# A change to a kernel

A Trainium2 kernel in raw Bass. Each change is traced through the code before it is run; then its result is given, and at the end why.

## The inputs

From the reference program:

~~~python
kernel_name = 'mk_flamingo_gated_d1_seqx_r8_4a3878'
~~~

The reference program's inputs, by name, type and shape:

~~~text
x: float32 [16, 128, 128]
ctx_1024: float32 [16, 128, 128]
g_xattn: float32 [1]
g_ffn: float32 [1]
L0_xattn_Wq: float32 [128, 128]
L0_xattn_bq: float32 [128]
L0_xattn_Wk: float32 [128, 128]
L0_xattn_bk: float32 [128]
L0_xattn_Wv: float32 [128, 128]
L0_xattn_bv: float32 [128]
L0_xattn_Wo: float32 [128, 128]
L0_xattn_bo: float32 [128]
L0_ffn_gate_w: float32 [128, 8]
L0_ffn_gate_b: float32 [8]
L0_ffn_w1: float32 [8, 128, 512]
L0_ffn_b1: float32 [8, 512]
L0_ffn_w2: float32 [8, 512, 128]
L0_ffn_b2: float32 [8, 128]
~~~

## The kernel

This version passes the check below. Parts that the changes do not touch are left out, as marked.

~~~python
import numpy as np
import concourse.bass as bass
from concourse import mybir
from contextlib import ExitStack
SEQS, QLEN, D = 16, 128, 128
HEADS, HD = 16, 8
EXPERTS, HID = 8, 512
TOKENS = SEQS * QLEN
P = 128
CHUNK = 4
CT = CHUNK * QLEN
CHUNKS = SEQS // CHUNK
# ... lines 13 to 20 left out
VZ = 2 * VW
# ... lines 22 to 24 left out
XW = D + EXPERTS
RW = 144
SCALE_AT, SHIFT_AT, TOKEN_AT = XW, XW + 1, XW + 2
WROW = HID + HC * D + HC
WARM = 10
EPS = 1e-5
GROUP = CHUNK
# ... lines 32 to 34 left out
FIRST_PACK = (("wk", D), ("bk", 1), ("wq", D), ("bq", 1), ("ident", P), ("bv", 1))
VALUE_PACK = (("wv", D),)
LATE_PACK = (("wo", D), ("wog", EXPERTS), ("gate_w", EXPERTS), ("centre", P), ("wo_rows", D), ("bo_col", 1),
# ... lines 38 to 40 left out
ROW_PACK = (("bo", D), ("bog", EXPERTS), ("gate_b", EXPERTS), ("gates", 2))
TERM_PARTS = {"q": (0, 1, 2, 0, 1, 0), "k": (0, 0, 0, 1, 1, 2)}
def build(nc, io):
# ... lines 44 to 48 left out
    with ExitStack() as ctx:
        def sb(name, shape, dt=fp32):
            return ctx.enter_context(nc.sbuf_tensor(name, shape, dt))
        def sem(name):
            return ctx.enter_context(nc.semaphore(name))
# ... lines 54 to 62 left out
        wk, bk, wq, bq, ident, bv = (field("first", FIRST_PACK, n) for n, _ in FIRST_PACK)
        wv = field("value", VALUE_PACK, "wv")
        wox = field("late", LATE_PACK, "wo", XW)
        (_, wog, gate_w, centre, wo_rows, bo_col, expert_no, region, upto, tiles_no, token_no, row_no, spare) = (
            field("late", LATE_PACK, n) for n, _ in LATE_PACK)
        upto = upto.rearrange("p (e f) -> p e f", e=EXPERTS)
        identb, before = (field("half", HALF_PACK, n) for n, _ in HALF_PACK)
        box = field("row", ROW_PACK, "bo", XW)
# ... lines 71 to 76 stand in the diff
        x = sb("x", [P, SEQS, XW])
        routed = sb("routed", [P, SEQS, RW])
        ctxT = sb("ctxT", [P, TOKENS])
        stats = sb("stats", [P, SEQS, 6])
        mv = sb("mv", [P, SEQS, 2])
        veps, shift, rstd, power, std = (sb(n, [P, SEQS]) for n in ("veps", "shift", "rstd", "power", "std"))
        stats2 = sb("stats2", [P, SEQS, 6])
        mv2 = sb("mv2", [P, SEQS, 2])
        veps2, rstd2 = sb("veps2", [P, SEQS]), sb("rstd2", [P, SEQS])
        xn = [sb(f"xn{u}", [P, CHUNK, D]) for u in range(RING)]
# ... lines 87 to 95 left out
        probs = [sb(f"probs{u}", [P, HALVES, 2, CHUNK, P]) for u in range(2)]
# ... lines 97 to 99 left out
        headsT = sb("headsT", [P, P])
# ... lines 101 to 119 left out
        R, LOADS = 6, 12
# ... lines 121 to 130 left out
        scaled = [take(D, "q") for u in range(R)]
        rowsT = [take(P, "q") for u in range(R)]
        hidT = [take(HC * P, "k").rearrange("p (c t) -> p c t", c=HC) for u in range(R)]
        result = [take(D, "k") for t in range(TILES)]
        pairs = [ctx.enter_context(nc.psum_tensor(f"pair{i}", [P, 2 * CT], fp32)) for i in range(3)]
        act_bank, dve_bank = (ctx.enter_context(nc.psum_tensor(f"bank{i}", [P, CT], fp32)) for i in (6, 7))
        bank = [pair[:, k * CT:(k + 1) * CT] for pair in pairs for k in range(2)]
# ... lines 138 to 142 left out
        projected = dve_bank[:, 256:256 + XW]
        gate_x = dve_bank[:, 392:392 + CHUNK * EXPERTS]
        ranks = dve_bank[:, 424:424 + (GROUP + 1) * EXPERTS].rearrange("p (t e) -> p t e", e=EXPERTS)
        s_first, s_wv, s_row, s_half, s_late, s_b2 = (
            sem(f"{n}_loaded") for n in ("first_pack", "value_pack", "row_pack", "half_pack", "late_pack", "b2_rows"))
        s_xin = [sem(f"x_{c}_loaded") for c in range(CHUNKS)]
        s_cin = [sem(f"ctx_{c}_loaded") for c in range(CHUNKS)]
        s_slots = [sem(f"other_slots_{c}_filled") for c in range(CHUNKS)]
        s_clear = {n: sem(f"{n}_stack_cleared") for n in "kq"}
        s_ones, s_vzero, s_azero = sem("ones_ready"), sem("v_columns_ready"), sem("act_bank_cleared")
        s_gates, s_spare = sem("gates_ready"), sem("spare_stored")
        s_veps, s_rstd, s_shift1 = sem("variance_plus_eps_ready"), sem("rstd_ready"), sem("row_shift_and_std_ready")
        s_xn = {e: sem(f"xn_ready_by_{e}") for e in ("act", "dve", "pool")}
        s_xt, s_xtc = sem("xn_transposed"), sem("xnT_ready")
        s_proj, s_high, s_rest, s_mid, s_low = (
            {n: sem(f"{n}_{what}") for n in "kq"} for what in ("projected", "high_ready", "rest_ready", "middle_ready", "low_ready"))
        s_stack = {n: [sem(f"{n}_stack_{c}_filled") for c in range(CHUNKS)] for n in "kq"}
# ... lines 160 to 166 stand in the diff
        s_s2, s_exp, s_pv, s_ot, s_ott = (sem(n) for n in (
            "shifted_halves_ready", "probs_halves_ready", "pv_done", "pv_evacuated", "pv_transposed"))
        s_rs, s_norm, s_ht, s_htc, s_wo, s_x1 = (sem(n) for n in (
            "sums_inverted", "heads_normalised", "heads_transposed", "headsT_ready", "output_projected", "x1_ready"))
        s_st2, s_ag2, s_veps2, s_rstd2 = (sem(n) for n in ("x1_stats_ready", "x1_moments_ready", "x1_veps_ready", "x1_rstd_ready"))
        s_shift, s_gexp, s_oh, s_rank, s_routed = (sem(n) for n in (
            "gate_logits_shifted", "gate_exp_ready", "choice_ready", "ranks_ready", "row_places_ready"))
        s_scat, s_scat_last = sem("first_rows_scattered"), sem("last_rows_scattered")
        s_base = sem("next_group_bases_ready")
        s_token = sem("tokens_found")
        s_again = sem("rows_read_again_marked")
        s_taba, s_tabb = sem("early_table_ready"), sem("late_table_ready")
        s_tile = [sem(f"tile_loaded_{u}") for u in range(LOADS)]
        s_out = sem("results_stored")
        s_wexp, s_b2g, s_w1 = sem("expert_weights_loaded"), sem("b2_gated"), sem("w1_in_place")
        s_z, s_tt, s_ttc, s_up, s_ra, s_rv, s_down, s_xb2, s_res = (sem(n) for n in (
            "rows_scaled", "rows_transposed", "rowsT_ready", "hidden_ready", "relu_by_act", "relu_by_dve",
            "expert_out_ready", "rows_with_b2_ready", "result_ready"))
        class Order:
            def __init__(self, eng, s):
                self.eng, self.sem, self.n, self.at = eng, s, 0, {}
            def after(self, ins):
                self.mark(ins, None)
                self.eng.wait_ge(self.sem, self.n)
            def mark(self, ins, what):
                self.n += 1
                ins.then_inc(self.sem, 1)
                self.at[what] = self.n
            def need(self, what):
                self.eng.wait_ge(self.sem, self.at[what])
        def wait(eng, s, value):
            if value > 0:
                eng.wait_ge(s, value)
        def chunk(c):
            return slice(c * CHUNK, (c + 1) * CHUNK)
        def tok(u):
            return slice(u * QLEN, (u + 1) * QLEN)
        def seq_of(n):
            return n // CHUNK, tok(n % CHUNK)
        ALL_STACK = 16 * TERMS
        LAG_MT, LAG_S2, LAG_PV, LAG_HT = 1, 3, 4, 5
        ACT_ROWS = 2
        FRONT_K, FRONT_Q, FRONT_G = {2: 2, 6: 3}, {3: 2, 7: 3}, {4: 2, 8: 3}
        ROUTE, PLACE = {9: 0, 13: 1}, {11: 0}
        def items(n):
            return [n - lag if 0 <= n - lag < SEQS else None for lag in (0, LAG_MT, LAG_S2, LAG_PV, LAG_HT)]
# ... lines 213 to 233 left out
        late_turned, late_projected = bank[2 * spare_pair], bank[2 * spare_pair + 1][:, 0:XW]
# ... lines 235 to 245 left out
        def group(g):
            return slice(g * GROUP, (g + 1) * GROUP)
        def out_place(t):
            if t < EARLY - 1:
                return bank[6][:, t * D:(t + 1) * D]
            return bank[5 + (t - EARLY + 1) % 2][:, 0:D]
        block = ctx.enter_context(nc.Block())
        @block.sync
        def _(sp):
            def load_x(c):
                sp.dma_start(x[:, chunk(c), 0:D], io["x"][:, chunk(c), :]).then_inc(s_xin[c], 16)
# ... lines 257 to 289 left out
            def padding():
                sp.dma_start(b2g[:, :, :].rearrange("p e d -> p (e d)"), io["b2"].to_broadcast([P, EXPERTS * D])).then_inc(s_b2, 16)
# ... lines 292 to 307 left out
            def load_tile(t):
                first = sp.value_load(tab[0:1, TILES + t:TILES + t + 1], min_val=0, max_val=EXPERTS * CAP)
                wait(sp, s_z, t - LOADS + 1)
# ... lines 311 to 322 left out
        def _(pool):
            order = Order(pool, s_pool)
            G = nc.gpsimd
            order.after(G.memset(power[:, :], -0.5))
            G.memset(kst[:, 0].rearrange("p g t -> p (g t)").bitcast(fp32), 0.0).then_inc(s_clear["k"], 1)
            G.memset(vall[:, :, :, VW:VZ + VW], 0.0)
            G.memset(vall[:, :, :, VZ + VW + HD:2 * VZ], 1.0)
            G.memset(vall[:, :, :, HD:VW], 1.0).then_inc(s_vzero, 1)
            def powers(c):
                pool.wait_ge(s_veps, c + 1)
                G.tensor_tensor(rstd[:, chunk(c)], veps[:, chunk(c)], power[:, chunk(c)], ALU.pow).then_inc(s_rstd, 1)
                pool.wait_ge(s_rstd, c + 1)
                order.after(G.tensor_tensor(shift[:, chunk(c)], mv[:, chunk(c), 0], rstd[:, chunk(c)], ALU.mult))
                order.after(G.tensor_scalar(shift[:, chunk(c)], shift[:, chunk(c)], -1.0, 0.0, ALU.mult, ALU.add))
                G.tensor_tensor(std[:, chunk(c)], veps[:, chunk(c)], rstd[:, chunk(c)], ALU.mult).then_inc(s_shift1, 1)
            def normalise(c):
                wait(pool, s_xt, c - RING + 1)
                for b in range(CHUNK):
                    at = c * CHUNK + b
                    ins = G.tensor_scalar(xn[c % RING][:, b, :], x[:, at, 0:D], rstd[:, at:at + 1], shift[:, at:at + 1],
                                          ALU.mult, ALU.add)
                ins.then_inc(s_xn["pool"], 1)
            def lower_parts(n, c):
                pool.wait_ge(s_rest[n], c + 1)
                if c >= RING:
                    pool.wait_ge(s_stack[n][c - RING], ALL_STACK)
                order.after(G.tensor_copy(part[n][c % RING][:, 1, :], rest[n][c % RING][:, :]))
                G.tensor_tensor(part[n][c % RING][:, 2, :], rest[n][c % RING][:, :], part[n][c % RING][:, 1, :], ALU.subtract)\
                 .then_inc(s_low[n], 1)
            def add_bias(c):
# ... lines 353 to 358 stand in the diff
                 .then_inc(s_xb, 1)
            def powers2(g, of=None):
                of = of or group(g)
                pool.wait_ge(s_veps2, g + 1)
                G.tensor_tensor(rstd2[:, of], veps2[:, of], power[:, of], ALU.pow).then_inc(s_rstd2, 1)
            def scatter(seqs):
                for t in seqs:
                    pool.wait_ge(s_routed, t // GROUP + 1)
                    pool.indirect_dma_start(rows_dram, bass.IndirectOffsetOnAxis(ap=rowpos[:, t:t + 1], axis=0),
                                            routed[:, t, :], None).then_inc(s_scat if t < SEQS - GROUP else s_scat_last, 16)
            def split_max(n):
                pool.wait_ge(s_mx, HALVES * (n + 1))
                wait(pool, s_mt, n - 1)
                order.after(G.tensor_copy(nmax[n % 2][:, :, 0, :], smax[n % 2][:, :, :]))
                G.tensor_tensor(nmax[n % 2][:, :, 1, :], smax[n % 2][:, :, :], nmax[n % 2][:, :, 0, :], ALU.subtract)\
                 .then_inc(s_nm, 1)
            def gate_b2():
                pool.wait_ge(s_b2, 16)
                G.tensor_scalar(b2g[:, :, :].rearrange("p e d -> p (e d)"), b2g[:, :, :].rearrange("p e d -> p (e d)"),
                                gates[:, 1:2], 0.0, ALU.mult, ALU.add).then_inc(s_b2g, 1)
# ... lines 379 to 424 left out
            def find_tokens(t):
# ... lines 426 to 428 left out
                G.tensor_tensor(token[:, t:t + 1], rows[t][:, TOKEN_AT:TOKEN_AT + 1].bitcast(i32), again[:, t:t + 1], ALU.add)\
# ... lines 430 to 439 left out
        def _(act):
            A = nc.scalar.activation
# ... lines 442 to 444 left out
            A(junk[:, :], onesb[:, 0:1], ACT.Exp)
# ... lines 446 to 450 left out
            def high(n, c):
# ... lines 452 to 454 left out
                A(part[n][c % RING][:, 0, :], front_bank(n, c), ACT.Identity, bias=bk if n == "k" else bq)\
                    .then_inc(s_high[n], 1)
            def middle(n):
                act.wait_ge(s_rest[n], 1)
                A(part[n][0][:, 1, :], rest[n][0][:, :], ACT.Copy).then_inc(s_mid[n], 1)
            def turn_out(c):
                act.wait_ge(s_xt, c + 1)
                wait(act, s_xg, c - RING + 1)
                A(xnT[c % RING][:, :], turned_bank(c), ACT.Copy).then_inc(s_xtc, 1)
            def values(c):
                act.wait_ge(s_v, c + 1)
                for r in range(2):
                    at = r * (VZ + VW)
                    ins = A(vall[:, chunk(c), :, at:at + HD].rearrange("p b j d -> p (b j) d"),
                            value_bank(c).rearrange("p (m r d) -> p m r d", r=2, d=HD)[:, :, r, :], ACT.Copy)
# ... lines 470 to 473 left out
            A(xn[0][:, 3, :], x[:, 3, 0:D], ACT.Identity, bias=shift[:, 3:4], scale=rstd[:, 3:4]).then_inc(s_xn["act"], 1)
# ... lines 475 to 482 left out
            A(gates[:, :], gate_in, ACT.Tanh).then_inc(s_gates, 1)
# ... lines 484 to 488 left out
            A(act_bank[:, :].rearrange("p (k d) -> p k d", d=P), spare[:, 0:P].unsqueeze(1).to_broadcast([P, CHUNK, P]), ACT.Copy)\
                .then_inc(s_azero, 1)
            def exponent(s, t):
                if t == 0:
                    wait(act, s_pv, s - 1)
                act.wait_ge(s_s2, HALVES * s + t + 1)
                A(probs[s % 2][:, t].rearrange("p h g q -> p (h g q)"), pairs[home["shifted", s, t]][:, :], ACT.Exp,
                  scale=HD ** -0.5).then_inc(s_exp, 1)
            def gate_exp(g):
                act.wait_ge(s_shift, g + 1)
                A(escore[:, group(g), :], shifted[:, group(g), :], ACT.Exp).then_inc(s_gexp, 1)
            def copy_max(m, turned=max_turned):
                wait(act, s_mrow[m % 4], 16 * (m // 4))
                if m >= 2:
                    act.wait_ge(s_mrow[(m - 2) % 4], 16 * ((m - 2) // 4 + 1))
                A(nmaxT[m % 2][:, :], turned, ACT.Copy).then_inc(s_mtc, 1)
            def copy_sums(v, out=pv_out):
# ... lines 506 to 513 stand in the diff
                    exponent(s, 0)
                if v is not None:
                    act.wait_ge(s_pv, v + 1)
                if m is not None:
                    act.wait_ge(s_mt, m + 1)
                if h is not None:
                    act.wait_ge(s_ht, h + 1)
                if v is not None:
                    copy_sums(v)
                if h is not None:
# ... lines 524 to 529 stand in the diff
                    act.dma_start(qst[6:P:32, c, :, u], nmaxT[m % 2][:, :]).then_inc(s_mrow[m % 4], 16)
                if n - 1 in ROUTE:
                    gate_exp(ROUTE[n - 1])
                if s is not None:
                    exponent(s, 1)
                if n in FRONT_K:
                    high("k", FRONT_K[n])
                    turn_out(FRONT_K[n])
                if n in FRONT_Q:
                    high("q", FRONT_Q[n])
                    values(FRONT_Q[n])
            exponent(13, 0)
            act.wait_ge(s_ht, 12)
# ... lines 543 to 551 stand in the diff
            act.wait_ge(s_ht, 13)
            copy_heads(12, late_heads)
# ... lines 554 to 559 stand in the diff
            act.wait_ge(s_ht, 14)
# ... lines 561 to 570 stand in the diff
            def scale_rows(t):
                act.wait_ge(s_tile[t % LOADS], 16 * (t // LOADS + 1))
                wait(act, s_tt, t - R + 1)
                A(scaled[t % R], rows[t][:, 0:D], ACT.Identity, bias=rows[t][:, SHIFT_AT:SHIFT_AT + 1],
                  scale=rows[t][:, SCALE_AT:SCALE_AT + 1]).then_inc(s_z, 1)
            def turn_rows(t):
                act.wait_ge(s_tt, t + 1)
                wait(act, s_up, t - R + 1)
                A(rowsT[t % R], bank[0][:, 0:P], ACT.Copy).then_inc(s_ttc, 1)
            def relu(t):
                act.wait_ge(s_up, t + 1)
                wait(act, s_down, t - R + 1)
                for c in range(HC if t < EARLY else HC - 1):
                    ins = A(hidT[t % R][:, c, :], bank[1 + t % 2][:, c * P:(c + 1) * P], ACT.Relu,
                            bias=w1cur[t % R][:, HID + c:HID + c + 1])
# ... lines 586 to 603 left out
        def _(dve):
            order = Order(dve, s_chain)
# ... lines 606 to 613 left out
            V.memset(routed[:, :, SCALE_AT:RW], 0.0)
            def first_stats(c):
                dve.wait_ge(s_xin[c], 16)
                for b in range(c * CHUNK, (c + 1) * CHUNK):
                    ins = V.bn_stats(stats[:, b, :], x[:, b, 0:D])
                order.after(ins)
                for b in range(c * CHUNK, (c + 1) * CHUNK):
                    ins = V.bn_aggr(mv[:, b, :], stats[:, b, :])
                order.after(ins)
                V.tensor_scalar(veps[:, chunk(c)], mv[:, chunk(c), 1], EPS, None, ALU.add).then_inc(s_veps, 1)
            def take_rest(n, c):
                dve.wait_ge(s_high[n], c + 1)
                wait(dve, s_low[n], c - RING + 1)
                V.scalar_tensor_tensor(out=rest[n][c % RING][:, :], in0=front_bank(n, c), scalar=bk if n == "k" else bq,
                                       in1=part[n][c % RING][:, 0, :], op0=ALU.add, op1=ALU.subtract).then_inc(s_rest[n], 1)
# ... lines 629 to 631 left out
            def x_gate(c, where):
                V.tensor_tensor(x[:, chunk(c), D:XW], where.rearrange("p (t e) -> p t e", e=EXPERTS),
                                std[:, chunk(c)].unsqueeze(2).to_broadcast([P, CHUNK, EXPERTS]), ALU.mult).then_inc(s_xg, 1)
            first_stats(0)
            dve.wait_ge(s_rstd, 1)
            for b in range(CHUNK - 1):
                ins = V.tensor_scalar(xn[0][:, b, :], x[:, b, 0:D], mv[:, b, 0:1], rstd[:, b:b + 1], ALU.subtract, ALU.mult)
# ... lines 639 to 649 left out
            V.tensor_copy(routed[:, :, TOKEN_AT].bitcast(i32), token_no.bitcast(i32))
            first_stats(3)
            take_rest("q", 1)
            def first_gates():
# ... lines 654 to 660 left out
                dve.wait_ge(s_gates, 1)
            turned = pv_turned.rearrange("p (j w) -> p j w", w=32)[:, :, 0:VZ].rearrange("p j (r d) -> p j r d", r=2)
            def maxima(q, t):
                if t == 0:
                    wait(dve, s_nm, q - 1)
                dve.wait_ge(s_s1, HALVES * q + t + 1)
# ... lines 667 to 675 stand in the diff
            def second_veps(g, of=None):
                of = of or group(g)
                dve.wait_ge(s_ag2, of.stop)
                V.tensor_scalar(veps2[:, of], mv2[:, of, 1], EPS, None, ALU.add).then_inc(s_veps2, 1)
            GE = [P, GROUP, EXPERTS]
            def wide(a):
                return a.unsqueeze(2).to_broadcast(GE)
# ... lines 683 to 690 stand in the diff
                order.need("logit")
                order.mark(V.tensor_tensor(logit[:, of, :], logit[:, of, :], all_rows(gate_b), ALU.add), "logit")
            def sort_logits(g):
                order.need("logit")
                for t in range(g * GROUP, (g + 1) * GROUP):
                    ins = V.max(top[:, t, :], logit[:, t, :])
                order.mark(ins, "top")
            def shift_logits(g):
                of = group(g)
# ... lines 700 to 707 left out
            def take_best(g):
                of = group(g)
                order.need("found")
                order.mark(V.tensor_copy(best2[:, of, :], found[:, of, 0:2]), "best")
            def how_far_apart(g):
                of = group(g)
                order.need("best")
                order.mark(V.tensor_tensor(apart[:, of], best2[:, of, 1], best2[:, of, 0], ALU.subtract), "apart")
            def take_lead(g):
                of = group(g)
                dve.wait_ge(s_gexp, g + 1)
                order.need("apart")
                order.mark(V.scalar_tensor_tensor(out=lead[:, of], in0=escore[:, of, 1], scalar=0.0, in1=apart[:, of],
                                                  op0=ALU.is_gt, op1=ALU.mult), "lead")
            def pick_later(g):
                of = group(g)
                order.need("lead")
                order.mark(V.scalar_tensor_tensor(out=pickno[:, of], in0=lead[:, of], scalar=0.0, in1=best2[:, of, 0],
                                                  op0=ALU.max, op1=ALU.add), "pick")
            def mark_choice(g):
                order.need("pick")
                V.tensor_tensor(chosenb[g][:, 0:GROUP, :], all_rows(expert_no), wide(pickno[:, group(g)]), ALU.is_equal)\
                 .then_inc(s_oh, 1)
            def sum_scores(g):
                of = group(g)
                V.reduce_sum(esum[:, of], escore[:, of, :], axis=AX.X)
                V.scalar_tensor_tensor(out=w_a[:, of], in0=lead[:, of], scalar=0.0, in1=escore[:, of, 1],
                                       op0=ALU.is_gt, op1=ALU.mult)
                order.mark(V.scalar_tensor_tensor(out=w_b[:, of], in0=lead[:, of], scalar=0.0, in1=escore[:, of, 0],
                                                  op0=ALU.is_le, op1=ALU.mult), "sums")
            def invert_sums(g):
                of = group(g)
                order.need("sums")
                V.reciprocal(erec[:, of], esum[:, of])
                order.mark(V.tensor_tensor(weight[:, of], w_a[:, of], w_b[:, of], ALU.add), "weight")
            def weigh_rows(g):
                of = group(g)
                order.need("weight")
                order.mark(V.tensor_tensor(weight[:, of], weight[:, of], erec[:, of], ALU.mult), "weight")
            def scale_rows(g):
                of = group(g)
                order.need("weight")
                order.mark(V.tensor_tensor(routed[:, of, SCALE_AT], weight[:, of], rstd2[:, of], ALU.mult), "scale")
            def shift_rows(g):
                of = group(g)
                order.need("scale")
                V.scalar_tensor_tensor(out=routed[:, of, SHIFT_AT], in0=mv2[:, of, 0], scalar=-1.0, in1=routed[:, of, SCALE_AT],
# ... lines 755 to 760 stand in the diff
                order.mark(ins, "logit")
                order.need("logit")
                for t in seqs:
                    ins = V.max(top[:, t, :], logit[:, t, :])
                order.mark(ins, "top")
                order.need("top")
                of = slice(seqs[0], seqs[-1] + 1)
                ins = V.tensor_tensor(shifted[:, of, :], top[:, of, :], top[:, of, 0:1].to_broadcast([P, len(seqs), EXPERTS]),
                                      ALU.subtract)
                if seqs[-1] == SEQS - 1:
                    ins.then_inc(s_shift, 1)
                for t in seqs:
# ... lines 773 to 785 left out
            def add_bases(g, ranks=ranks):
                of = group(g)
                order.mark(V.tensor_tensor(hit[:, of, :], ranks[:, 0:GROUP, :], all_rows(base(g)), ALU.add), "hit")
                V.tensor_tensor(base(g + 1), ranks[:, GROUP, :], base(g), ALU.add).then_inc(s_base, 1)
            def keep_chosen(g):
                of = group(g)
                order.need("hit")
                order.mark(V.tensor_tensor(hit[:, of, :], hit[:, of, :], chosenb[g][:, 0:GROUP, :], ALU.mult), "hit")
            def sum_places(g):
                of = group(g)
                order.need("hit")
                order.mark(V.reduce_sum(place[:, of], hit[:, of, :], axis=AX.X), "place")
            def round_places(g):
                of = group(g)
# ... lines 800 to 807 left out
            def past_ends(tiles, of_each):
                shape = [P, tiles, EXPERTS]
                order.after(V.tensor_tensor(tab8[:, :, :], upto, of_each.unsqueeze(1).to_broadcast(E88), ALU.mult))
# ... lines 811 to 814 left out
                if tiles == LATE:
                    V.tensor_tensor(past_limit[:, :, :], past[:, :, :], limit_step[:, :].unsqueeze(1).to_broadcast(shape), ALU.mult)
                order.after(V.tensor_tensor(past[:, 0:tiles, :], past[:, 0:tiles, :],
                                            adjust[:, :].unsqueeze(1).to_broadcast(shape), ALU.mult))
                order.after(V.reduce_sum(tile_r[:, 0:tiles], past[:, 0:tiles, :], axis=AX.X))
            def count_rows():
                dve.wait_ge(s_base, GROUPS - 1)
# ... lines 822 to 828 left out
            def adjust_starts():
                order.need("full")
                order.mark(V.tensor_scalar(adjust[:, :], full[:, :], -float(P), float(CAP), ALU.mult, ALU.add), "adjust")
            def spread_full():
                order.mark(V.tensor_tensor(tab8[:, :, :], upto, full[:, :].unsqueeze(1).to_broadcast(E88), ALU.mult), "ends")
# ... lines 834 to 844 left out
            def step_past():
                order.need("tile_e")
                order.need("adjust")
                order.mark(V.tensor_tensor(past[:, 0:EARLY, :], past[:, 0:EARLY, :],
                                           adjust[:, :].unsqueeze(1).to_broadcast(early_shape), ALU.mult), "past")
                order.mark(V.tensor_scalar(tile_at[:, 0:EARLY], tiles_no[:, 0:EARLY], float(P), float(P), ALU.mult, ALU.add), "tile_at")
# ... lines 851 to 855 left out
            def write_starts():
# ... lines 857 to 859 left out
                V.tensor_tensor(tab[:, TILES:TILES + EARLY], tile_at[0:1, 0:EARLY], tile_r[0:1, 0:EARLY], ALU.add).then_inc(s_taba, 1)
            def early_done():
                order.after(V.tensor_tensor(behind[:, :], full[:, :], ends[:, :], ALU.subtract))
                order.after(V.tensor_scalar(behind[:, :], behind[:, :], float(EARLY), 0.0, ALU.add, ALU.max))
                order.after(V.tensor_tensor(done[:, 0:EXPERTS], behind[:, :], full[:, :], ALU.min))
                order.after(V.tensor_tensor(behind[:, :], done[:, 1:EXPERTS + 1], done[:, 0:EXPERTS], ALU.subtract))
                V.tensor_scalar(first_at[:, :], done[:, 0:1], float(P), float(P), ALU.mult, ALU.add)
            def late_table():
                dve.wait_ge(s_base, GROUPS)
                V.tensor_tensor(limit_step[:, :], limit[:, 1:EXPERTS + 1], limit[:, 0:EXPERTS], ALU.subtract)
                order.after(V.scalar_tensor_tensor(out=count_i[:, :], in0=limit[:, 0:EXPERTS], scalar=float(P - 1), in1=region,
                                                   op0=ALU.add, op1=ALU.subtract))
# ... lines 872 to 875 left out
                order.after(V.tensor_scalar(adjust[:, :], adjust[:, :], float(P), float(CAP), ALU.mult, ALU.add))
                past_ends(LATE, left[:, :])
                order.after(V.tensor_scalar(tile_at[:, :], tiles_no[:, 0:LATE], float(P), first_at[:, 0:1], ALU.mult, ALU.add))
                order.after(V.tensor_tensor(tile_r[:, :], tile_at[:, :], tile_r[:, :], ALU.add))
                order.after(V.reduce_sum(tile_end[:, :], past_limit[:, :, :], axis=AX.X))
                order.after(V.tensor_scalar(tile_end[:, :], tile_end[:, :], limit[:, 0:1], -float(P), ALU.add, ALU.add))
                V.tensor_scalar(tab[:, EARLY:TILES], tile_e[0:1, :], float(EXPERTS - 1), None, ALU.min)
                V.tensor_tensor(tab[:, TILES + EARLY:2 * TILES], tile_r[0:1, :], tile_end[0:1, :], ALU.min).then_inc(s_tabb, 1)
                order.after(V.tensor_tensor(tile_at[:, :], tile_r[:, :], tile_end[:, :], ALU.subtract))
                V.tensor_scalar(again[:, EARLY:TILES], tile_at[:, :], row_no, float(TOKENS), ALU.is_gt, ALU.mult).then_inc(s_again, 1)
            def weighted_heads(v):
                V.reciprocal(rsum[:, :, :], turned[:, :, :, HD]).then_inc(s_rs, 1)
                dve.wait_ge(s_rs, v + 1)
# ... lines 889 to 904 stand in the diff
                if g1 is not None:
                    shift_logits(g1)
                    find_experts(g1)
                if g2 is not None:
                    pick_later(g2)
# ... lines 910 to 917 stand in the diff
                    sum_places(g3)
                    shift_rows(g3)
                maxima(q, 1)
                if n == 0:
                    first_gates()
                if g0 is not None:
                    scale_logits(g0)
# ... lines 925 to 930 left out
                if j >= 0 and g0 is None:
                    gather_moments(j)
                if g0 is not None:
                    bias_logits(g0)
# ... lines 935 to 946 left out
                if h is not None:
                    dve.wait_ge(s_wo, h + 1)
                if n in FRONT_G:
                    dve.wait_ge(s_xgp, FRONT_G[n] - 1)
                if n in PLACE:
                    dve.wait_ge(s_rank, PLACE[n] + 1)
# ... lines 953 to 959 stand in the diff
                    sort_logits(g0)
                if g1 is not None:
                    take_lead(g1)
                if g2 is not None:
                    add_bases(g2)
                    weigh_rows(g2)
# ... lines 966 to 983 stand in the diff
            second_veps(2)
            dve.wait_ge(s_ott, 13)
            weighted_heads(12)
            dve.wait_ge(s_ott, 14)
# ... lines 988 to 996 stand in the diff
            find_experts(2)
            take_best(2)
            how_far_apart(2)
            take_lead(2)
            pick_later(2)
# ... lines 1002 to 1008 left out
            sum_places(2)
            scale_rows(2)
            shift_rows(2)
            round_places(2)
            dve.wait_ge(s_ott, 15)
# ... lines 1014 to 1022 stand in the diff
            spread_full()
            dve.wait_ge(s_ott, 16)
# ... lines 1025 to 1042 stand in the diff
            logits_of((12, 13, 14), 4)
            logits_of((15,), 5)
            take_best(3)
            how_far_apart(3)
            early_done()
            weigh(GROUPS - 1)
# ... lines 1049 to 1053 left out
            def copy_w1(t, e):
                wait(dve, s_up, t - R + 1)
                wait(dve, s_ra, t - R + 1)
                V.tensor_copy(w1cur[t % R], wexp[:, ds(e, 1), HC * D:WROW].rearrange("p a w -> p (a w)")).then_inc(s_w1, 1)
            def add_b2(t, e):
                dve.wait_ge(s_tile[t % LOADS], 16 * (t // LOADS + 1))
                V.tensor_tensor(result[t], rows[t][:, 0:D], b2g[:, ds(e, 1), :].rearrange("p a d -> p (a d)"), ALU.add)\
                 .then_inc(s_xb2, 1)
            def relu(t):
# ... lines 1063 to 1065 left out
                V.tensor_scalar(hidT[t % R][:, c, :], bank[3 + t % 2][:, 0:P], w1cur[t % R][:, HID + c:HID + c + 1], 0.0,
                                ALU.add, ALU.max).then_inc(s_rv, 1)
            def add_out(t):
                dve.wait_ge(s_down, max(t + 1, EARLY - 1))
                dve.wait_ge(s_xb2, t + 1)
                V.scalar_tensor_tensor(out=result[t], in0=out_place(t), scalar=gates[:, 1:2], in1=result[t],
                                       op0=ALU.mult, op1=ALU.add).then_inc(s_res, 1)
# ... lines 1073 to 1092 left out
        def _(pe):
            M, T = nc.tensor.matmul, nc.tensor.transpose
            def project_k(c):
                pe.wait_ge(s_cin[c], 16)
                M(front_bank("k", c), wk, ctxT[:, c * CT:(c + 1) * CT], start=True, stop=True).then_inc(s_proj["k"], 1)
            def turn_x(c):
                for t in range(CHUNK):
                    ins = T(turned_bank(c)[:, t * P:(t + 1) * P], xn[c % RING][:, t, :], ident)
                ins.then_inc(s_xt, 1)
            def project_q(c):
                pe.wait_ge(s_xtc, c + 1)
                M(front_bank("q", c), wq, xnT[c % RING][:, :], start=True, stop=True).then_inc(s_proj["q"], 1)
            def project_v(c):
                for b in range(CHUNK):
                    at = c * CHUNK + b
                    ins = M(value_bank(c)[:, b * D:(b + 1) * D], ctxT[:, at * QLEN:(at + 1) * QLEN], wv, start=True, stop=True)
                ins.then_inc(s_v, 1)
            def gate_of_x(c, where):
                for b in range(CHUNK):
                    ins = M(where[:, b * EXPERTS:(b + 1) * EXPERTS], xnT[c % RING][:, tok(b)], gate_w, start=True, stop=True)
                return ins
            def keep_warm(times, where=bank[5]):
                for k in range(times):
                    M(where, onesb[:, :], onesb[:, 0:1].to_broadcast([P, CT]), start=True, stop=True)
# ... lines 1117 to 1127 left out
            M(bank[7][:, 0:EXPERTS], centre, gate_w, start=True, stop=True).then_inc(s_gwp, 1)
# ... lines 1129 to 1132 left out
            M(bank[7][:, 8:16], wo_rows, gwc[:, :], start=True, stop=True)
            M(bank[7][:, 16:24], bo_col.to_broadcast([P, P]), gwc[:, :], start=True, stop=True)
# ... lines 1135 to 1162 left out
            def scores(q, t):
                c, u = seq_of(q)
                if q % CHUNK == 0 and t == 0:
# ... lines 1166 to 1170 left out
                for g in range(CHUNK * t, CHUNK * (t + 1)):
                    for hp in range(2):
                        at = CT * hp + P * (g % CHUNK)
                        ins = M(out[:, at:at + P], qst[rows64(hp), c, g, u], kst[rows64(hp), c, g, u], start=True, stop=True)
                ins.then_inc(s_s1, 1)
            def shifted_scores(s, t):
# ... lines 1177 to 1181 left out
                for g in range(CHUNK * t, CHUNK * (t + 1)):
                    for hp in range(2):
                        at = CT * hp + P * (g % CHUNK)
                        ins = M(out[:, at:at + P], kst[rows64(hp), c, g, u], qst[rows64(hp), c, g, u], start=True, stop=True)
                ins.then_inc(s_s2, 1)
            def rank(g, ranks=ranks):
                pe.wait_ge(s_oh, g + 1)
                M(ranks, before, chosenb[g][:, :, :], start=True, stop=False)
                for b in range(GROUP):
                    ins = M(ranks[:, b + 1:, :], onesb[:, :], chosenb[g][:, b:b + 1, :].to_broadcast([P, GROUP - b, EXPERTS]),
                            start=False, stop=b == GROUP - 1)
                ins.then_inc(s_rank, 1)
            def weigh_values(v, pv_out=pv_out):
                pe.wait_ge(s_exp, HALVES * (v + 1))
                pe.wait_ge(s_vc, v // CHUNK + 1)
                for half in range(HALVES):
                    for r in range(2):
                        for j in range(CHUNK):
                            ins = M(pv_out[32 * j:32 * j + VZ, half, :], vall[:, v, CHUNK * half + j, VZ * r:VZ * (r + 1)],
# ... lines 1201 to 1205 left out
            def turn_heads(h, out=heads_turned):
                pe.wait_ge(s_norm, h + 1)
                T(out, heads_out[:, :, :, :].rearrange("p j r d -> p (j r d)"), ident).then_inc(s_ht, 1)
            def turn_sums(v):
                pe.wait_ge(s_ot, v + 1)
                for half in range(HALVES):
# ... lines 1212 to 1219 stand in the diff
                    shifted_scores(s, 0)
                scores(q, 0)
                if m is not None or v is not None or h is not None:
                    if n == LAG_MT:
                        pe.wait_ge(s_azero, 1)
                    wait(pe, s_ot, n - LAG_PV)
                    wait(pe, s_mtc, n - LAG_MT)
                    wait(pe, s_htc, n - LAG_HT)
# ... lines 1228 to 1247 left out
                if n in FRONT_Q:
                    c = FRONT_Q[n]
                    pair_free(("q", c, 0))
                    project_v(c)
                    project_q(c)
                if v is not None or h is not None or n in FRONT_G or n in PLACE:
# ... lines 1254 to 1259 stand in the diff
                    turn_sums(v)
                if h is not None:
                    project_out(h)
                if n in FRONT_G:
                    gate_of_x(FRONT_G[n], gate_x).then_inc(s_xgp, 1)
                if n in PLACE:
                    rank(PLACE[n])
# ... lines 1267 to 1269 left out
            turn_max(15, late_max)
            turn_heads(11, late_heads)
            pe.wait_ge(s_ot, 12)
            pe.wait_ge(s_mtc, 15)
            pe.wait_ge(s_htc, 11)
# ... lines 1275 to 1280 stand in the diff
            shifted_scores(14, 1)
            pe.wait_ge(s_base, 2)
            turn_sums(12)
            weigh_values(13)
            pe.wait_ge(s_mtc, 16)
# ... lines 1286 to 1291 stand in the diff
            shifted_scores(15, 1)
            pe.wait_ge(s_ot, 14)
            weigh_values(14)
            pe.wait_ge(s_exp, HALVES * 15 + 1)
            rank(2, late_ranks)
            weigh_values(15, late_sums)
# ... lines 1298 to 1318 stand in the diff
            def turn_rows(t):
                pe.wait_ge(s_z, t + 1)
                wait(pe, s_ttc, t)
                T(bank[0][:, 0:P], scaled[t % R], ident).then_inc(s_tt, 1)
            def up(t):
                pe.wait_ge(s_ttc, t + 1)
                pe.wait_ge(s_w1, t + 1)
                wait(pe, s_ra, t - 1)
                wait(pe, s_rv, t - 1 - EARLY)
                for c in range(HC):
                    out = bank[1 + t % 2][:, c * P:(c + 1) * P] if t < EARLY or c < HC - 1 else bank[3 + t % 2][:, 0:P]
                    ins = M(out, w1cur[t % R][:, c * P:(c + 1) * P], rowsT[t % R], start=True, stop=True)
                ins.then_inc(s_up, 1)
            def down(t):
# ... lines 1333 to 1339 left out
                for c in range(HC):
                    ins = M(out_place(t), hidT[t % R][:, c, :], wexp[:, ds(e, 1), c * D:(c + 1) * D].rearrange("p a d -> p (a d)"),
# ... lines 1342 to 1350 left out
def kernel(x, ctx_1024, g_xattn, g_ffn, L0_xattn_Wq, L0_xattn_bq, L0_xattn_Wk, L0_xattn_bk, L0_xattn_Wv, L0_xattn_bv,
# ... lines 1352 to 1355 left out
    a = {k: np.asarray(v) for k, v in dict(
        x=x, ctx=ctx_1024, wq=L0_xattn_Wq, bq=L0_xattn_bq, wk=L0_xattn_Wk, bk=L0_xattn_bk, wv=L0_xattn_Wv,
        bv=L0_xattn_bv, wo=L0_xattn_Wo, bo=L0_xattn_bo, gw=L0_ffn_gate_w, gb=L0_ffn_gate_b, w1=L0_ffn_w1,
        b1=L0_ffn_b1, w2=L0_ffn_w2, b2=L0_ffn_b2, gx=g_xattn, gf=g_ffn).items()}
    def by_parity(w):
        return w.reshape(PAIRS, 2, HD, -1).transpose(1, 2, 0, 3).reshape(D, -1)
# ... lines 1362 to 1366 left out
    values = {
        "wq": by_parity(a["wq"]).T, "wk": by_parity(a["wk"]).T, "wv": a["wv"].T, "wo": a["wo"].T,
        "wog": np.zeros((D, EXPERTS), f), "wo_rows": a["wo"], "bo_col": a["bo"][:, None], "bog": np.zeros((1, EXPERTS), f),
        "centre": (np.eye(D) - np.full((D, D), 1 / D)).astype(f),
        "bq": by_parity(a["bq"]), "bk": by_parity(a["bk"]), "bv": a["bv"][:, None], "bo": a["bo"][None],
        "gates": np.concatenate([a["gx"], a["gf"]])[None], "gate_w": a["gw"], "gate_b": a["gb"][None],
        "ident": np.eye(P, dtype=f), "identb": np.eye(P, dtype=ml_dtypes.bfloat16),
# ... lines 1374 to 1380 left out
    arrays = {
# ... lines 1382 to 1384 left out
        "x": a["x"].transpose(1, 0, 2), "ctxT": a["ctx"].transpose(2, 0, 1).reshape(D, TOKENS),
        "wexp": np.concatenate([a["w2"].reshape(EXPERTS, HC, P, D).transpose(0, 2, 1, 3).reshape(EXPERTS, P, HC * D), a["w1"],
# ... lines 1387 to 1394 left out
    io["out"] = nc.dram_tensor("out", [TOKENS, D], mybir.dt.float32, kind="ExternalOutput").ap()
    build(nc, io)
    r = run_bass_kernel_spmd(nc, [feed], core_ids=[0])
    return r.results[0]["out"].reshape(SEQS, QLEN, D)
~~~

## The check

Each version is built for the chip and then run in the instruction-level simulator with its race detector on. The run must end, and the outputs must be finite and agree with the reference within bounds. A version can fail by a data race, a semaphore race, a deadlock, NaN or inf, wrong values, a read of memory that it has not written, or a refusal by the build. The simulator fills memory that was never written with NaN and refuses most reads of bytes that still belong to an earlier tile.

## Change 1, to the kernel above

~~~diff
--- before.py
+++ after.py
@@ -71,6 +71,7 @@
         _, bog, gate_b, gate_in = (field("row", ROW_PACK, n) for n, _ in ROW_PACK)
         gates = sb("gates", [P, 2])
         junk = sb("junk", [P, 1])
+        bvg = sb("bvg", [P, 1])
         onesb = sb("onesb", [P, P], bf16)
         gwc = sb("gwc", [P, EXPERTS])
         b2g = sb("b2g", [P, EXPERTS, D])
@@ -160,7 +161,7 @@
         s_v, s_vc = sem("v_projected"), sem("v_ready")
         s_gwp, s_gwc, s_gox, s_wog = (sem(n) for n in ("gate_centred", "gwc_ready", "gate_products_ready", "wog_ready"))
         s_xgp, s_xg, s_xb = sem("x_gate_products_ready"), sem("x_gate_ready"), sem("x_plus_bias_ready")
-        s_pool, s_chain = sem("pool_own_order"), sem("dve_own_order")
+        s_pool, s_chain, s_bvg = sem("pool_own_order"), sem("dve_own_order"), sem("gated_v_bias_ready")
         s_s1, s_mx, s_nm, s_mt, s_mtc = (sem(n) for n in (
             "score_halves_ready", "maxima_halves_taken", "max_split", "max_transposed", "max_copied"))
         s_mrow = [sem(f"max_rows_stored_{u}") for u in range(4)]
@@ -353,6 +354,7 @@
                 if c == 0:
                     pool.wait_ge(s_gates, 1)
                     pool.wait_ge(s_wog, 1)
+                    G.tensor_tensor(bvg[:, :], bv, gates[:, 0:1], ALU.mult).then_inc(s_bvg, 1)
                     order.after(G.tensor_tensor(box, box, gates[:, 0:1].to_broadcast([P, XW]), ALU.mult))
                 pool.wait_ge(s_xg, c + 1)
                 G.tensor_tensor(x[:, chunk(c), :], x[:, chunk(c), :], box.unsqueeze(1).to_broadcast([P, CHUNK, XW]), ALU.add)\
@@ -506,8 +508,14 @@
                 wait(act, s_ott, v - 1)
                 A(oT[v % 2][:, :, :], out, ACT.Copy).then_inc(s_ot, 1)
             def copy_heads(h, turned=heads_turned):
+                if h == 0:
+                    act.wait_ge(s_gates, 1)
+                    act.wait_ge(s_bvg, 1)
                 wait(act, s_wo, h)
-                A(headsT[:, :], turned, ACT.Identity, bias=bv).then_inc(s_htc, 1)
+                A(headsT[:, :], turned, ACT.Identity, bias=bvg[:, :], scale=gates[:, 0:1]).then_inc(s_htc, 1)
+            def copy_x1(h, projected=projected):
+                act.wait_ge(s_wo, h + 1)
+                A(routed[:, h, 0:XW], projected, ACT.Copy).then_inc(s_x1, 1)
             for n in range(SEQS):
                 q, m, s, v, h = items(n)
                 if s is not None:
@@ -524,6 +532,8 @@
                     copy_heads(h)
                 if m is not None:
                     copy_max(m)
+                if h is not None and h > 0:
+                    copy_x1(h - 1)
                 if m is not None and m < ACT_ROWS:
                     c, u = seq_of(m)
                     act.wait_ge(s_mtc, m + 1)
@@ -543,9 +553,11 @@
             act.wait_ge(s_mt, 16)
             copy_max(15, late_max)
             copy_heads(11, late_heads)
+            copy_x1(10)
             exponent(13, 1)
             act.wait_ge(s_pv, 13)
             copy_sums(12)
+            copy_x1(11, late_projected)
             exponent(14, 0)
             act.wait_ge(s_pv, 14)
             copy_sums(13)
@@ -554,6 +566,7 @@
             exponent(14, 1)
             exponent(15, 0)
             gate_exp(2)
+            copy_x1(12, late_projected)
             exponent(15, 1)
             act.wait_ge(s_pv, 15)
             copy_sums(14)
@@ -561,10 +574,13 @@
             copy_heads(13, late_heads)
             act.wait_ge(s_pv, 16)
             copy_sums(15, late_sums)
+            copy_x1(13, late_projected)
             act.wait_ge(s_ht, 15)
             copy_heads(14, late_heads)
+            copy_x1(14, late_projected)
             act.wait_ge(s_ht, 16)
             copy_heads(15, late_heads)
+            copy_x1(15, late_projected)
             def copy_w1(t):
                 e = act.value_load(tab[0:1, t:t + 1], min_val=0, max_val=EXPERTS - 1)
                 A(w1cur[t % R], wexp[:, ds(e, 1), HC * D:WROW].rearrange("p a w -> p (a w)"), ACT.Copy).then_inc(s_w1, 1)
@@ -667,9 +683,8 @@
                 V.reduce_max(smax[q % 2][:, :, CHUNK * t:CHUNK * (t + 1)],
                              pairs[home["score", q, t]][:, :].rearrange("p (h g k) -> p h g k", h=2, g=CHUNK), axis=AX.X)\
                     .then_inc(s_mx, 1)
-            def moments(j):
-                dve.wait_ge(s_x1, j + 1)
-                V.bn_stats(stats2[:, j, :], routed[:, j, 0:D]).then_inc(s_st2, 1)
+            def moments(j, projected=projected):
+                V.bn_stats(stats2[:, j, :], projected[:, 0:D]).then_inc(s_st2, 1)
             def gather_moments(j):
                 dve.wait_ge(s_st2, j + 1)
                 V.bn_aggr(mv2[:, j, :], stats2[:, j, :]).then_inc(s_ag2, 1)
@@ -683,8 +698,9 @@
             def all_rows(a):
                 return a.unsqueeze(1).to_broadcast(GE)
             def scale_logits(g):
+                of = group(g)
                 dve.wait_ge(s_rstd2, g + 1)
-                of = group(g)
+                dve.wait_ge(s_x1, of.stop)
                 order.mark(V.tensor_tensor(logit[:, of, :], routed[:, of, D:XW], wide(rstd2[:, of]), ALU.mult), "logit")
             def bias_logits(g):
                 of = group(g)
@@ -755,6 +771,7 @@
                                        op0=ALU.mult, op1=ALU.mult)
             def logits_of(seqs, count):
                 dve.wait_ge(s_rstd2, count)
+                dve.wait_ge(s_x1, seqs[-1] + 1)
                 for t in seqs:
                     ins = V.scalar_tensor_tensor(out=logit[:, t, :], in0=routed[:, t, D:XW], scalar=rstd2[:, t:t + 1], in1=gate_b,
                                                  op0=ALU.mult, op1=ALU.add)
@@ -889,16 +906,11 @@
                 wait(dve, s_ht, v)
                 V.tensor_tensor(heads_out[:, :, :, :], turned[:, :, :, 0:HD],
                                 rsum[:, :, :].unsqueeze(3).to_broadcast([P, PAIRS, 2, HD]), ALU.mult).then_inc(s_norm, 1)
-            def add_x(h, projected=projected):
-                dve.wait_ge(s_xb, h // CHUNK + 1)
-                V.scalar_tensor_tensor(out=routed[:, h, 0:XW], in0=projected, scalar=gates[:, 0:1], in1=x[:, h, :],
-                                       op0=ALU.mult, op1=ALU.add).then_inc(s_x1, 1)
             for n in range(SEQS):
                 q, m, s, v, h = items(n)
                 g0, g1, g2, g3 = (ROUTE.get(n - k) for k in range(4))
                 j = n - LAG_HT - 1
                 if g0 is not None:
-                    moments(j)
                     gather_moments(j)
                     second_veps(g0)
                 maxima(q, 0)
@@ -910,8 +922,6 @@
                 if g3 is not None:
                     keep_chosen(g3)
                     scale_rows(g3)
-                if j >= 0 and g0 is None:
-                    moments(j)
                 if g2 is not None:
                     mark_choice(g2)
                 if g3 is not None:
@@ -953,7 +963,7 @@
                 if v is not None:
                     weighted_heads(v)
                 if h is not None:
-                    add_x(h)
+                    moments(h)
                 if n in FRONT_G:
                     x_gate(FRONT_G[n], gate_x)
                 if g0 is not None:
@@ -966,18 +976,16 @@
             dve.wait_ge(s_ott, 12)
             dve.wait_ge(s_wo, 11)
             weighted_heads(11)
-            add_x(10)
+            moments(10)
             weigh_rows(1)
-            moments(10)
             gather_moments(10)
             dve.wait_ge(s_rank, 2)
             add_bases(1)
             scale_rows(1)
             dve.wait_ge(s_wo, 12)
-            add_x(11, late_projected)
+            moments(11, late_projected)
             keep_chosen(1)
             shift_rows(1)
-            moments(11)
             sum_places(1)
             gather_moments(11)
             round_places(1)
@@ -988,9 +996,8 @@
             weighted_heads(13)
             scale_logits(2)
             dve.wait_ge(s_wo, 13)
-            add_x(12, late_projected)
+            moments(12, late_projected)
             bias_logits(2)
-            moments(12)
             sort_logits(2)
             gather_moments(12)
             shift_logits(2)
@@ -1014,9 +1021,8 @@
             weighted_heads(14)
             count_rows()
             dve.wait_ge(s_wo, 14)
-            add_x(13, late_projected)
+            moments(13, late_projected)
             count_tiles()
-            moments(13)
             count_full()
             gather_moments(13)
             adjust_starts()
@@ -1025,18 +1031,16 @@
             weighted_heads(15)
             sum_ends()
             dve.wait_ge(s_wo, 15)
-            add_x(14, late_projected)
+            moments(14, late_projected)
             mark_past()
-            moments(14)
             number_experts()
             gather_moments(14)
             step_past()
             second_veps(3, slice(12, 15))
             sum_steps()
             dve.wait_ge(s_wo, 16)
-            add_x(15, late_projected)
+            moments(15, late_projected)
             write_experts()
-            moments(SEQS - 1)
             write_starts()
             gather_moments(SEQS - 1)
             second_veps(3, slice(15, 16))
@@ -1212,8 +1216,10 @@
                     ins = T(pv_turned[:, half * P:(half + 1) * P], oT[v % 2][:, half, :], ident)
                 ins.then_inc(s_ott, 1)
             def project_out(h, out=projected):
+                pe.wait_ge(s_xb, h // CHUNK + 1)
+                M(out, ident, x[:, h, :], start=True, stop=False)
                 pe.wait_ge(s_htc, h + 1)
-                M(out, headsT[:, :], wox, start=True, stop=True).then_inc(s_wo, 1)
+                M(out, headsT[:, :], wox, start=False, stop=True).then_inc(s_wo, 1)
             for n in range(SEQS):
                 q, m, s, v, h = items(n)
                 if s is not None:
@@ -1254,6 +1260,7 @@
                     pe.wait_ge(s_vc, 2)
                     wait(pe, s_norm, n - LAG_PV)
                     wait(pe, s_x1, n - LAG_HT)
+                    wait(pe, s_st2, n - LAG_HT)
                     wait(pe, s_xg, len([k for k in FRONT_G if k < n]) + 2)
                     wait(pe, s_base, len([k for k in PLACE if k < n]))
                 if v is not None:
@@ -1275,6 +1282,7 @@
             weigh_values(12)
             pe.wait_ge(s_norm, 12)
             pe.wait_ge(s_x1, 11)
+            pe.wait_ge(s_st2, 11)
             rank(1)
             project_out(11, late_projected)
             shifted_scores(14, 0)
@@ -1286,6 +1294,7 @@
             turn_heads(12, late_heads)
             turn_sums(13)
             pe.wait_ge(s_x1, 12)
+            pe.wait_ge(s_st2, 12)
             project_out(12, late_projected)
             shifted_scores(15, 0)
             turn_heads(13, late_heads)
@@ -1298,21 +1307,25 @@
             pe.wait_ge(s_norm, 14)
             turn_sums(14)
             pe.wait_ge(s_x1, 13)
+            pe.wait_ge(s_st2, 13)
             project_out(13, late_projected)
             pe.wait_ge(s_htc, 14)
             turn_heads(14, late_heads)
             pe.wait_ge(s_norm, 15)
             turn_sums(15)
             pe.wait_ge(s_x1, 14)
+            pe.wait_ge(s_st2, 14)
             project_out(14, late_projected)
             pe.wait_ge(s_htc, 15)
             turn_heads(15, late_heads)
             pe.wait_ge(s_x1, 15)
+            pe.wait_ge(s_st2, 15)
             project_out(15, late_projected)
             pe.wait_ge(s_ot, 16)
             pe.wait_ge(s_veps2, GROUPS + 1)
             keep_warm(12, bank[2 * home["shifted", SEQS - 1, 0]])
             pe.wait_ge(s_x1, SEQS)
+            pe.wait_ge(s_st2, SEQS)
             rank(GROUPS - 1)
             keep_warm(2, bank[2 * home["shifted", SEQS - 1, 0]])
             pe.wait_ge(s_wexp, 16 * EXPERTS)
~~~

### Trace

1. Hunks in order.
 - `bvg` [P,1] is added in SBUF.
 - Semaphore `s_bvg` is added.
 - Pool's `add_bias(0)` writes `bvg = bv * gates[:, 0:1]`.
 - ACT's `copy_heads` uses `scale=gates`, `bias=bvg`, with two waits at h=0. A new `copy_x1` copies `projected` into `routed[:, h, 0:XW]` and increments `s_x1`.
 - ACT's loop calls `copy_x1(h - 1)`, and its tail calls 10 to 15.
 - DVE's `moments` reads `projected` in PSUM instead of `routed`. `scale_logits` and `logits_of` wait on `s_x1`.
 - DVE's `add_x` is removed. `moments` takes its places.
 - PE's `project_out` becomes two matmuls, `ident` by `x` and then `headsT` by `wox`, with a wait on `s_xb`.
 - PE waits on `s_st2` beside `s_x1` before rewriting the bank.

2. Algebra. The old result was `gate*(wox.T(turned+bv)) + x`. ACT now computes `gate*turned + gate*bv`; the Trainium skill's ScalarE page gives `func(scale*in + bias)`. The matmul of `ident` with `x[:, h, :]` gives x itself, [128,136]. `box` is already gated and added to x by Pool before `s_xb`. The sum is the same value, all in fp32.

3. Accumulation. `start=True` into `projected` (bank 7, columns 256 to 391) sets 136 columns. Could another group's start clear those bits before the `start=False` matmul? Between the two stands only `pe.wait_ge(s_htc, h + 1)`, and PE issues nothing else. `turn_sums` precedes both, while `rank` and `gate_of_x` follow both. 136 columns is under 512. The second matmul therefore adds.

4. `bvg` operands. Pool reads `bv` (first pack) and `gates` in SBUF, so no PSUM operand goes to Pool. `gates` is ordered by `s_gates`. Is `bv` loaded? Pool waits on `s_wog`, which stands behind the gate products of PE. Pool's `lower_parts` waits on `s_rest`, behind `s_high`, and those instructions used `bk` from the same pack. The direct waits on that pack are left out. ACT reads `bvg` after `s_bvg`.

5. Start of the loop. At n=5, ACT stops at `s_bvg` before `copy_max(4)`. Does Pool need that copy first? DVE formerly needed `s_xb` 1 at the end of n=5, so `add_bias(0)` stands no later than `split_max(5)`. That call needs `s_mx` 12 and `s_mt` 4. PE reaches `scores(5, *)` with `s_mtc` 4 and does not need `copy_max(4)`. Pool's exact order is left out, but this bound closes the question.

6. Trips.
 - n=5, h=0: PE waits for nothing on `s_x1`, `project_out(0)` gives `s_wo`=1, and DVE runs `moments(0)`, so `s_st2`=1.
 - n=6, h=1: ACT waits on `s_ht` 2, copies the heads, then `copy_x1(0)` waits on `s_wo` 1 and gives `s_x1`=1. PE late in n=6 needs `s_x1` 1 and `s_st2` 1. ACT needs only PE's earlier work of that trip.
 - n=9: `scale_logits(0)` needs `s_x1` 4, from `copy_x1(3)` in ACT's trip 9. That needs `s_ht` 5, hence `weighted_heads(4)` of trip 8, and `s_mt` 9, hence maxima of trip 8. DVE has already passed `maxima(9, 1)`. No cycle shows.
 - n=15: ACT copies x1(9). The tail takes 10. DVE's tail holds `weighted_heads(11)` and `moments(10)` exactly where the old code held `add_x(10)`; the loop's exit is left out.

7. Tail order.
 - PE's `s_x1` 11 comes from `copy_x1(10)`, which needs `s_wo` 11 from trip 15.
 - `project_out(11)` needs `s_htc` 12, and `copy_heads(11)` precedes `copy_x1(10)` on ACT. `copy_x1(11)` then meets `s_wo` 12.
 - `scale_logits(2)` needs `s_x1` 12, which ACT gave before `copy_sums(13)`, and DVE already has `s_ott` 14 from it.
 - `gate_exp(2)` needs `s_shift` 3, whose chain needs x1 up to 11 only. `copy_x1(12)` follows it on ACT.
 - `project_out(13)` needs `s_x1` 13, `s_st2` 13 and `s_htc` 14; all are reachable.
 - `copy_x1(13)` needs `s_wo` 14 and stands before `copy_heads(14)`, while `project_out(13)` needs only `copy_heads(13)`.
 - For 14 and 15 the chain is `turn_heads`, `copy_heads`, `project_out`, `copy_x1`, with `moments` freeing `s_st2` 15 and 16. `logits_of` waits on 15 and then 16. No cycle closes.

8. Overwrites by PE. Before the next trip's writes of bank 7, PE waits on `s_x1` n-5 and `s_st2` n-5, so both readers of `projected` are done. At n=8, `gate_of_x` writes bank 7 after `project_out(3)`: could `copy_x1(3)` read then? It runs in ACT's trip 9, behind `s_ht` 5, which PE signals after that write, and the Trainium skill's TensorE page states that matmuls complete in program order. `rank(1)` in the tail waits on `s_x1` 11 and `s_st2` 11. Closed.

9. Readers of `routed`. `s_x1` is now ACT's. Every DVE read of `routed[:, of, D:XW]` is behind `scale_logits`' `of.stop` wait (4, 8, 12) or that of `logits_of`. The scatter follows `s_routed`, later in the same DVE chain. ACT writes columns 0 to 135, and DVE's memset covers `SCALE_AT` onwards. The two are disjoint.

10. ACT against DVE on one bank. In the loop, does `copy_x1(h - 1)` meet DVE's reads? `weighted_heads` of that trip comes after `turn_sums`, which PE holds behind `s_x1`. `moments(h - 1)` is one trip earlier on DVE, but no wait puts it before ACT's copy. In the tail `moments(15, late_projected)` and `copy_x1(15, late_projected)` both leave on `s_wo` 16 and read overlapping columns. Neither changes a byte, so as data the values hold. The Trainium skill's PSUM page, however, says that two engines reading one bank and quadrant at once collide on the chip, reads against reads included. Whether the simulator reports two reads is not shown by any printed line. This stays a real hardware hazard and the one open suspicion.

11. Semaphores. `s_x1` has only ACT incrementing it, and `s_st2` only DVE. `s_bvg` has one increment and one wait. No wait on these three can be met by increments from two engines.

12. Weighing. No missing write, cycle, stale read or wrong algebra was found. The riskiest new access is ACT's read of `projected` beside DVE's `moments`. PE's overwrite is closed by the paired waits on `s_x1` and `s_st2`, but the pair of reads is unordered. In a check that looks for conflicting accesses, two reads of unchanged bytes most likely pass. The forecast is a pass, with a bank conflict as the main alternative.

Verdict before the run: it passes the check (chance of passing: 69 in 100).

### Result

The version failed with a data race.

~~~text
PsumBankConflict: PSUM bank conflict (core 0): Activation READ(bank7) and the earlier DVE READ(bank7) both use PSUM bank 7, partitions 0-31, and nothing orders them: the earlier instruction is DVE instruction #81 and engine Activation is only synchronized with DVE instructions through #80.
Prior Instruction I-1699 : DVE BNStats out=[dt.float32@stats2_set:[[96, 128], [1, 6]]] in=[dt.float32@bank7_set+256:[[512, 128], [1, 128]]]  update:S[x1_stats_ready]++1
[cut]
~~~

## Trying a fix

Step 10 found it: `copy_x1` reads bank 7 unordered after `moments`, the BNStats (DVE #81, Activation synchronized through #80; message cut). ACT must wait on `s_st2`. `x_gate(3)` and `add_bases(0)` also read bank 7 between those two readers, so `s_xg` and `s_base` waits are needed too.

~~~diff
--- before.py
+++ after.py
@@ -516,4 +516,7 @@
             def copy_x1(h, projected=projected):
                 act.wait_ge(s_wo, h + 1)
+                act.wait_ge(s_st2, h + 1)
+                act.wait_ge(s_xg, len([k for k in FRONT_G if k <= h + LAG_HT]) + 2)
+                wait(act, s_base, len([k for k in PLACE if k <= h + LAG_HT]))
                 A(routed[:, h, 0:XW], projected, ACT.Copy).then_inc(s_x1, 1)
             for n in range(SEQS):
~~~

Each copy now follows the moments of the same sequence; `copy_x1(3)` also follows `s_xg` 4 and `copy_x1(6)` follows `s_base` 1. Those increments come from DVE's preceding trip, or in the tail before DVE needs that copy, so no cycle appears. DVE's next bank reads stay behind PE's `s_x1` waits. The main risk is a conflict in the late bank, where the placement of `late_ranks` is left out. Chance of passing: 82 in 100.

The patched version passed the check.

The run confirms that the patched version builds and passes; it was not run on a chip. The patch cures the fault: the copy stays on ACT, and its overlap with `moments`, `x_gate(3)` or `add_bases(0)` is given up. The kept `s_wo` wait adds no order, since `moments(h)` already stands behind it. No run tested the `s_xg` and `s_base` waits alone. That the late bank needs no further wait rests on the run, since the placement of `late_ranks` is left out.

## Why change 1 failed

Deciding rule, from the PSUM page that step 10 names: two engines may not access one bank and quadrant at the same time, reads included. Before the change only `add_x` on DVE read `projected`, and `moments` read `routed` in SBUF.

A chip can be harmed: the page measures ScalarE-read with VectorE-read collisions returning wrong data. In the failing version's tail, `s_wo` 16 releases both reads.

The trace in hindsight. Step 10 cited the collision rule, then doubted that the simulator reports two reads. Step 12 turned this into "two reads of unchanged bytes most likely pass". That was assumed. Step 12 itself named "a bank conflict as the main alternative". Unchanged bytes are no defence under that rule.

Step 10 was also too narrow: of DVE's reads in the loop it took up only `weighted_heads` and `moments`. At n=8, step 8 rightly cleared PE's `gate_of_x` write against `copy_x1(3)`, but neither step tested DVE's `x_gate` read of `gate_x`, columns 392 onward of the same bank. Nothing printed orders that read before ACT's trip 9. `add_bases(0)` at n=11 against `copy_x1(6)` is similar. The definitions of `projected`, `gate_x` and `ranks` on `dve_bank` show it. The patched version orders both with its `s_xg` and `s_base` waits.

To carry over. When a change moves a PSUM read to another engine, list every access of that bank by each engine, reads and disjoint columns included, and require a semaphore path between each cross-engine pair that shares a quadrant.
